# A change to a kernel

A Trainium2 kernel in raw Bass. Each change is traced through the code before it is run; then its result is given, and at the end why.

## The inputs

From the reference program:

~~~python
kernel_name = 'mk_gnn_resnorm_d4_gnn_r32_ee6f84'
~~~

The reference program's inputs, by name, type and shape:

~~~text
x: float32 [2048, 64]
src: int32 [65536]
dst: int32 [65536]
edge_attr_16: float32 [65536, 16]
L0_gnn_Wq: float32 [64, 64]
L0_gnn_bq: float32 [64]
L0_gnn_Wk: float32 [64, 64]
L0_gnn_bk: float32 [64]
L0_gnn_Wv: float32 [64, 64]
L0_gnn_bv: float32 [64]
L0_gnn_Wo: float32 [64, 64]
L0_gnn_bo: float32 [64]
L0_gnn_pos_enc: float32 [125, 4, 16]
L1_gnn_W_l: float32 [64, 64]
L1_gnn_b_l: float32 [64]
L1_gnn_W_r: float32 [64, 64]
L1_gnn_b_r: float32 [64]
L1_gnn_W_e: float32 [64, 16]
L1_gnn_att: float32 [1, 8, 8]
L1_gnn_bias: float32 [64]
L1_gnn_gamma: float32 [64]
L1_gnn_beta: float32 [64]
L2_gnn_W1: float32 [128, 128]
L2_gnn_b1: float32 [128]
L2_gnn_W2: float32 [128, 64]
L2_gnn_b2: float32 [64]
L3_gnn_w_neigh: float32 [64, 64]
L3_gnn_w_self: float32 [64, 64]
L3_gnn_b_self: float32 [64]
~~~

## The kernel

This version passes the check below. Parts that the changes do not touch are left out, as marked.

~~~python
import concourse.bass as bass
from concourse import mybir
from contextlib import ExitStack
F32 = mybir.dt.float32
BF16 = mybir.dt.bfloat16
I32 = mybir.dt.int32
ALU = mybir.AluOpType
ACT = mybir.ActivationFunctionType
AX = mybir.AxisListType
N = 2048
E = 65536
C = 64
P = 128
NB = N // P
G = 4
# ... lines 16 to 22 stand in the diff
H1, D1 = 8, 8
ED = 16
HID = 128
NG = P // H1
KG = NQ * G // NG
TL = KG * P
IXQ = 4
# ... lines 30 to 32 left out
SLOTS = 2
GS = 4
def build(nc, io, out):
    ctx = ExitStack()
    with ctx:
        def sb(name, shape, dt=F32):
            return ctx.enter_context(nc.sbuf_tensor(name, shape, dt))
        sems = {}
        def S(name):
            if name not in sems:
                sems[name] = ctx.enter_context(nc.semaphore(name))
            return sems[name]
        xl_dram = nc.dram_tensor("xl_table", (N, C), F32, kind="Internal").ap()
# ... lines 46 to 52 stand in the diff
        col_i = sb("col_i", [P, NT], I32)
        col_f = sb("col_f", [P, NT])
        part_i = sb("part_i", [P, 1], I32)
        part_f = sb("part_f", [P, 1])
# ... lines 57 to 74 left out
        sq = sb("sq", [P, NB * HID])
# ... lines 76 to 78 left out
        nrm = sb("nrm", [P, NB * H1])
        xT = sb("xT", [C + 1, N])
        aggT = sb("aggT", [P, N])
        tab3 = sb("tab3", [P, 3, NB * HID], BF16)
        cnt = sb("cnt", [P, NB])
# ... lines 84 to 89 stand in the diff
        cqb = sb("cqb", [P, NT])
        bqb = sb("bqb", [P, NT])
        selF = sb("selF", [P, NT])
        begun = sb("begun", [P, NT])
# ... lines 94 to 110 stand in the diff
        attn = sb("attn", [P, G * H0])
        atr = [sb(f"atr{s}", [P, G * ED]) for s in range(GS)]
        atT = [sb(f"atT{s}", [G * ED, P]) for s in range(SLOTS)]
        lg = sb("lg", [P, NQ * G * H1])
# ... lines 115 to 119 left out
        dst_f, src_f, k_f, i_f = (keyT[:, k * EC:(k + 1) * EC] for k in range(4))
        idrow = [lgT[:, k * 3 * EC // 2:(k + 1) * 3 * EC // 2].bitcast(BF16) for k in range(2)]
        idb0 = [lgT[:, (2 + k) * 3 * EC // 2:(3 + k) * 3 * EC // 2].bitcast(BF16) for k in range(GS)]
# ... lines 123 to 127 left out
        ps = ctx.enter_context(nc.psum_tensor("ps", [P, 8, 512], F32))
        acc = ps[:, 0:4, :].rearrange("p a b -> p (a b)")
        top = ps[:, 4:8, :].rearrange("p a b -> p (a b)")
        kv = [ps[:, 4 + s, :] for s in range(SLOTS)]
        ga = [ps[:, 6 + s, :] for s in range(SLOTS)]
        halves = ((0, P), (P, NT - P))
        def split(ap, width):
            return ap.rearrange("p (b c) -> p b c", c=width)
        def done(eng, name, m):
            if isinstance(m, int) and m < 0:
                return
            eng.wait_ge(S(name), m + 1)
        def steps(eng, body):
            for s in range(GS):
                body(s, s, 0)
# ... lines 143 to 148 stand in the diff
                seen[name] = seen.get(name, 0) + 1
                eng.wait_ge(S(name), seen[name])
# ... lines 151 to 153 left out
        def _(sp):
            wait_next = counted(sp)
            def load(dst, src, name):
                sp.dma_start(dst, src).then_inc(S(name), 16)
# ... lines 158 to 176 left out
            for dst, src in weights:
                load(dst, src, "w_in")
            def bring_ids(layer, q, s, dst, width):
                done(sp, f"{layer}_ohT", q - GS)
                load(dst, ids_dram[bass.ds(q, 1), 0:width].to_broadcast([P, width]), f"{layer}_ids{s}")
            wait_next("idrow_made")
# ... lines 183 to 221 stand in the diff
                sp.wait_ge(S(name), 16 * n)
        @block.gpsimd
        def _(pool):
            wait_next = counted(pool)
            pool.iota(col_i[:, :], pattern=[[1, NT]], base=0, channel_multiplier=0).then_inc(S("iota"), 1)
            pool.iota(part_i[:, :], pattern=[[0, 1]], base=0, channel_multiplier=1).then_inc(S("iota"), 1)
            pool.memset(ident[:, :], 0.0).then_inc(S("pool_set"), 1)
            pool.memset(gmask[:, :], 1.0).then_inc(S("pool_set"), 1)
            pool.wait_ge(S("pool_set"), 2)
            pool.affine_select(out=ident[:, :], in_=ident[:, :], compare_op=ALU.not_equal, fill=1.0, base=0,
                               pattern=[[-1, P]], channel_multiplier=1).then_inc(S("ident"), 1)
            pool.affine_select(out=gmask[:, :], in_=gmask[:, :], compare_op=ALU.is_ge, fill=0.0, base=0,
                               pattern=[[-ED, G]], channel_multiplier=1).then_inc(S("pool_set"), 1)
            pool.wait_ge(S("pool_set"), 3)
            pool.affine_select(out=gmask[:, :], in_=gmask[:, :], compare_op=ALU.is_ge, fill=0.0, base=ED - 1,
                               pattern=[[ED, G]], channel_multiplier=-1).then_inc(S("gmask"), 1)
            def gather(layer, table, dst, used):
# ... lines 239 to 278 stand in the diff
            gather("l3", x3_dram, slim, "l3_sum")
        @block.tensor
        def _(pe):
            wait_next = counted(pe)
            def transpose_nodes(src, width, made):
                for b in range(NB):
                    last = pe.transpose(top[0:width, b * P:(b + 1) * P], src(b), ident[:, :])
                last.then_inc(S(made), 1)
            def project(dst, lhs, weight, width, name=None, start=True, stop=True):
                for b in range(NB):
                    last = pe.matmul(dst(b), lhs[:, b * P:(b + 1) * P], weight, start=start, stop=stop,
                                     skip_group_check=True)
                if name:
                    last.then_inc(S(name), 1)
            def zero_sums():
                wait_next("sums_free")
                for k in range(4):
                    pe.matmul(ps[:, k, :], zeros[0:1, 0:P], zeros[0:1, :], start=True, stop=True,
                              skip_group_check=True)
            def block_of(q):
                return pe.value_load(btab[0:1, bass.ds(q, 1)], min_val=0, max_val=NB - 1)
            def take_targets(layer, q, s, width, used):
# ... lines 301 to 303 left out
                for j in range(G):
                    for part in range(3):
                        last = pe.matmul(ga[s % SLOTS][:, j * width:(j + 1) * width],
                                         ohT[s % SLOTS][:, j * P:(j + 1) * P],
                                         tab3[:, part, bass.ds(b * width, width)], start=part == 0, stop=part == 2)
                last.then_inc(S(f"{layer}_ga"), 1)
            def sum_rows(layer, q, s, rhs, width, wait_rows):
                b = block_of(q)
                wait_rows()
                done(pe, f"{layer}_oh", q)
                for j in range(G):
# ... lines 315 to 330 stand in the diff
                for r, ids in enumerate((dst_f, k_f, i_f)):
# ... lines 332 to 338 stand in the diff
                pe.transpose(ps[0:C, 0, k * C:(k + 1) * C], wraw[:, k * C:(k + 1) * C], ident[0:C, 0:C])
            pe.matmul(ps[0:G * ED, 1, 0:C], weraw[:, :], ident[0:C, 0:C],
# ... lines 341 to 344 left out
            project(lambda b: acc[:, b * C:(b + 1) * C], xT, wq[:, :], C)
            pe.matmul(ps[0:NI, 2, 0:2 * C], xT[:, 0:NI], wkv[:, :], start=True, stop=True).then_inc(S("qkv_ps"), 1)
            wait_next("tables_made")
            zero_sums()
            def take_sources(q, s):
                done(pe, "l0_ohT", q)
# ... lines 351 to 370 stand in the diff
            wait_next("aggT_made")
            project(lambda b: acc[:, b * C:(b + 1) * C], aggT[0:C, :], wo[:, :], C, "proj_ps")
# ... lines 373 to 375 left out
            project(lambda b: acc[:, b * P:(b + 1) * P], xT, wlr[:, :], P, "proj_ps")
            def take1(q, s, i):
                pe.wait_ge(S(f"l1_attr{s}"), i * 16 + 16)
                done(pe, "l1_z", q - SLOTS)
                pe.nop(nofuse=True)
                pe.transpose(ga[s % SLOTS][0:G * ED, 2 * P:3 * P], atr[s][:, :], ident[:, :]).then_inc(S("l1_tr"), 1)
# ... lines 382 to 394 left out
            wait_next("xr_made")
# ... lines 396 to 417 left out
            for n, k in enumerate(range(0, KG, 4)):
                done(pe, "ex_out", n - 8)
                for j in range(4):
                    last = pe.transpose(ps[:, n % 8, j * P:(j + 1) * P], lgT[:, (k + j) * P:(k + j + 1) * P],
                                        ident[:, :])
                last.then_inc(S("ex_in"), 1)
# ... lines 424 to 431 stand in the diff
            project(lambda b: acc[:, b * P:(b + 1) * P], xT[0:C, :], w1a[:, :], P)
            project(lambda b: top[:, b * P:(b + 1) * P], xT, w1b[:, :], P, "proj_ps")
            zero_sums()
            take_targets("l2", 0, 0, HID, "l2_z")
            def step2(q, s, i):
                take_targets("l2", q + 1, (s + 1) % GS, HID, "l2_z")
                sum_rows("l2", q, s, lambda s, j: pay[s % SLOTS][:, j, :], HID, lambda: done(pe, "l2_relu", q))
            steps(pe, step2)
            wait_next("agg_made")
            transpose_nodes(lambda b: rows[:, b * P:(b + 1) * P], HID, "aggT_ps")
            wait_next("aggT_made")
            project(lambda b: acc[:, b * C:(b + 1) * C], aggT, w2[:, :], C, "proj_ps")
            wait_next("x_made")
# ... lines 445 to 452 stand in the diff
            transpose_nodes(lambda b: h[:, b, :], C, "aggT_ps")
            wait_next("aggT_made")
            for b in range(NB):
                pe.matmul(acc[:, b * C:(b + 1) * C], aggT[0:C, b * P:(b + 1) * P], wns[0:C, 0:C],
                          start=True, stop=False, skip_group_check=True)
                last = pe.matmul(acc[:, b * C:(b + 1) * C], xT[:, b * P:(b + 1) * P], wns[:, C:2 * C],
# ... lines 459 to 461 left out
        def _(act):
            wait_next = counted(act)
            def copy_banks(dst, width, ready, made):
                wait_next(ready)
# ... lines 466 to 471 stand in the diff
            copy_banks(xT, C, "xT_ps", "xT_made")
            root(nrm[:, 0:NB * H0], nrm[:, 0:NB * H0])
            root(nrm[0:NI, 0:H0], nrm[0:NI, 0:H0])
            root(nrm[0:KVOL, 0:H0], nrm[0:KVOL, 0:H0])
# ... lines 476 to 494 stand in the diff
                    done(act, "bank_in", bank)
                    act.activation(dst[:, k * P:(k + 4) * P], ps[:, bank % 8, :], ACT.Copy) \
# ... lines 497 to 500 left out
            for n, k in enumerate(range(0, KG, 4)):
                done(act, "ex_in", n)
# ... lines 503 to 516 stand in the diff
            copy_banks(aggT, C, "aggT_ps", "aggT_made")
            root(st2[:, :], st2[:, :])
        @block.vector
        def _(v):
            wait_next = counted(v)
            chain = [0]
            def link(ins):
                chain[0] += 1
                ins.then_inc(S("vector_chain"), 1)
                v.wait_ge(S("vector_chain"), chain[0])
            def over(vec, k):
                return vec[:, k:k + 1, :].to_broadcast([P, NB, C])
            def per_row(t, width=C):
                return t[:, :, None].to_broadcast([P, NB, width])
            v.memset(ones[:, :], 1.0)
# ... lines 532 to 539 stand in the diff
            link(v.tensor_single_scalar(notfirst[:, :], part_f[:, :], 0.0, op=ALU.is_gt))
            v.wait_ge(S("dst_in"), 16)
            link(v.tensor_single_scalar(blk[:, :], dst_i[:, 0:1], 7, op=ALU.arith_shift_right))
            link(v.tensor_copy(qc[:, 0:1], blk[:, :]))
            link(v.scalar_tensor_tensor(out=qc[:, 1:2], in0=qc[:, 0:1], scalar=notfirst[:, 0:1],
                                        in1=part_f[:, :], op0=ALU.mult, op1=ALU.add))
            v.tensor_scalar(begun[:, :], col_f[:, :], qc[:, 1:2], None, ALU.is_ge).then_inc(S("begun_made"), 1)
# ... lines 547 to 562 left out
            for k, (a, n) in enumerate(halves):
                last = v.tensor_tensor(qcol[0:n, 2 + k:3 + k], qcol[0:n, k:k + 1], ps[0:n, 1, k:k + 1], ALU.subtract)
            link(last)
            v.tensor_scalar(selF[:, :], cqb[:, :], part_f[:, 0:1], None, ALU.is_equal).then_inc(S("sel_made"), 1)
            link(v.tensor_scalar(qcol[:, 0:1], qcol[:, 2:3], float(P), None, ALU.mult))
# ... lines 568 to 585 stand in the diff
                link(v.tensor_scalar(dst_f[0:n, :], ps[0:n, 3 * k, :], qcol[0:n, k:k + 1], -1.0,
                                     ALU.subtract, ALU.max))
                v.tensor_single_scalar(idrow[k][0:n, 0:EC], dst_f[0:n, :], float(P), op=ALU.min)
                v.tensor_copy(idrow[k][0:n, EC:2 * EC], ps[0:n, 3 * k + 1, :])
                link(v.tensor_copy(idrow[k][0:n, 2 * EC:3 * EC], ps[0:n, 3 * k + 2, :]))
            v.memset(sq[:, 0:1], 0.0).then_inc(S("idrow_made"), 2)
            wait_next("wt_ps")
            v.tensor_copy(wlr[0:C, :], ps[0:C, 0, 0:2 * C])
            v.tensor_copy(wns[0:C, :], ps[0:C, 0, 2 * C:4 * C])
            v.wait_ge(S("gmask"), 1)
            for j in range(G):
                last = v.tensor_scalar(web[:, j, :], ps[0:G * ED, 1, 0:C], gmask[:, j:j + 1], None, ALU.mult)
            last.then_inc(S("wt_made"), 1)
            def normalise(dst, src, parts, heads):
# ... lines 600 to 612 left out
            def thirds(dst3, src, tmp):
                link(v.tensor_copy(dst3(0), src))
                link(v.tensor_tensor(tmp, src, dst3(0), ALU.subtract))
                link(v.tensor_copy(dst3(1), tmp))
                link(v.tensor_tensor(tmp, tmp, dst3(1), ALU.subtract))
                link(v.tensor_copy(dst3(2), tmp))
            normalise(tab[:, 0:NB * C], hf, P, NB * H0)
# ... lines 620 to 647 stand in the diff
                v.tensor_tensor(pay[s % SLOTS][:, :, 0:C].rearrange("p j (h d) -> p j h d", d=D0),
# ... lines 649 to 656 stand in the diff
                link(v.tensor_tensor(h[:, :, :], h[:, :, :], per_row(st1), ALU.subtract))
                link(v.tensor_tensor(split(sq[:, 0:NB * C], C), h[:, :, :], h[:, :, :], ALU.mult))
                link(v.reduce_sum(st2[:, :], split(sq[:, 0:NB * C], C), AX.X))
                v.tensor_scalar(st2[:, :], st2[:, :], 1.0 / C, 1e-5, ALU.mult, ALU.add).then_inc(S("square_sum"), 1)
                wait_next("root")
                link(v.reciprocal(st3[:, :], st2[:, :]))
                if gamma is None:
                    v.tensor_tensor(dst, h[:, :, :], per_row(st3), ALU.mult).then_inc(S("x_made"), 1)
# ... lines 665 to 670 left out
            accb = split(acc, P)
            v.tensor_copy(cnt[:, :], accb[:, :, C])
            v.tensor_copy(h[:, :, :], accb[:, :, 0:C]).then_inc(S("agg_made"), 1)
# ... lines 674 to 677 left out
            link(v.tensor_tensor(h[:, :, :], split(acc[:, 0:NB * C], C), over(vecs, VBO), ALU.add))
            link(v.scalar_tensor_tensor(out=h[:, :, :], in0=x[:, :, :], scalar=2.0, in1=h[:, :, :],
                                        op0=ALU.mult, op1=ALU.add))
            norm(x[:, :, :])
            wait_next("proj_ps")
            v.tensor_copy(split(rows[:, 0:NB * C], C), accb[:, :, 0:C]).then_inc(S("xl_made"), 1)
            link(v.tensor_copy(split(tab[:, 0:NB * C], C), accb[:, :, C:P]))
# ... lines 685 to 694 stand in the diff
                done(v, "l1_lky", q)
                v.tensor_tensor(split(wgt[:, :], C), split(lky[:, :], C),
                                vecs[:, VATT:VATT + 1, :].to_broadcast([P, G, C]), ALU.mult) \
                    .then_inc(S("l1_wgt"), 1)
                done(v, "l1_wgt", q)
                v.reduce_sum(lg[:, bass.ds(q * G * H1, G * H1)], split(wgt[:, :], D1), AX.X).then_inc(S("l1_lg"), 1)
# ... lines 701 to 708 left out
            v.tensor_tensor(by_tile(run[:, :]), lg[:, :].rearrange("p (g k h) -> p g k h", g=NG, h=H1),
                            by_group(pen[:, 0:NQ * G]), ALU.add).then_inc(S("l1_logits"), 1)
# ... lines 711 to 753 left out
            for k in range(2):
                last = v.tensor_copy(carry[:, k:k + 1], ps[:, 4 + k, 0:1])
            link(last)
            scan_right(lgT[:, :], carry[:, 0:1])
            link(v.tensor_copy(keyT[:, :], run[:, :]))
            scan_left(keyT[:, :], carry[:, 1:2])
            v.tensor_tensor(lgT[:, :], lgT[:, :], run[:, :], ALU.subtract).then_inc(S("shift_made"), 1)
# ... lines 761 to 767 stand in the diff
                v.tensor_tensor(pay[s % SLOTS][:, :, 0:C].rearrange("p j (h d) -> p j h d", d=D1),
# ... lines 769 to 775 stand in the diff
            link(v.reciprocal(den, den))
            v.tensor_copy(h[:, :, :], accb[:, :, 0:C])
            link(v.memset(sq[:, 0:1], 0.0))
            hh = h[:, :, :].rearrange("p b c -> p (b c)")
            link(v.tensor_tensor(split(hh, D1), split(hh, D1), den[:, :, None].to_broadcast([P, NB * H1, D1]),
                                 ALU.mult))
            link(v.tensor_tensor(h[:, :, :], h[:, :, :], over(vecs, VBIAS), ALU.add))
            link(v.tensor_tensor(h[:, :, :], h[:, :, :], x[:, :, :], ALU.add))
            norm(None, gamma=True)
            link(v.tensor_tensor(h[:, :, :], h[:, :, :], x[:, :, :], ALU.add))
            norm(x[:, :, :])
            wait_next("proj_ps")
            v.tensor_copy(rows[:, 0:NB * HID], acc).then_inc(S("a_made"), 1)
            link(v.tensor_copy(tab, top))
# ... lines 790 to 800 stand in the diff
            done(v, "l2_sum", NQ - 1)
            v.wait_ge(S("a_out"), 16)
            v.tensor_copy(rows[:, 0:NB * HID], acc).then_inc(S("agg_made"), 1)
            link(v.tensor_tensor(h[:, :, :], over(vecs, VB2), per_row(cnt), ALU.mult))
            wait_next("proj_ps")
            link(v.tensor_tensor(h[:, :, :], h[:, :, :], split(acc[:, 0:NB * C], C), ALU.add))
            link(v.tensor_tensor(h[:, :, :], h[:, :, :], per_row(rdeg), ALU.mult))
            link(v.tensor_tensor(h[:, :, :], h[:, :, :], x[:, :, :], ALU.add))
            norm(x[:, :, :])
            v.memset(sq[:, 0:1], 0.0).then_inc(S("sums_free"), 1)
            def step3(q, s, i):
                onehot("l3", q, s)
            steps(v, step3)
            done(v, "l3_sum", NQ - 1)
            v.tensor_tensor(h[:, :, :], accb[:, :, 0:C], per_row(rdeg), ALU.mult).then_inc(S("agg_made"), 1)
            wait_next("proj_ps")
            v.wait_ge(S("x3_out"), 16)
            link(v.tensor_tensor(h[:, :, :], split(acc[:, 0:NB * C], C), x[:, :, :], ALU.add))
# ... lines 819 to 823 left out
def kernel(**inputs):
# ... lines 825 to 829 left out
    arrays, io = {}, {}
    for name in _INS:
        a = _np.ascontiguousarray(inputs[name])
        arrays[f"in_{name}_dram"] = a
        io[name] = nc.dram_tensor(f"in_{name}_dram", a.shape, _mybir.dt.from_np(a.dtype), kind="ExternalInput").ap()
# ... lines 835 to 838 left out
~~~

## The check

Each version is built for the chip and then run in the instruction-level simulator with its race detector on. The run must end, and the outputs must be finite and agree with the reference within bounds. A version can fail by a data race, a semaphore race, a deadlock, NaN or inf, wrong values, a read of memory that it has not written, or a refusal by the build. The simulator fills memory that was never written with NaN and refuses most reads of bytes that still belong to an earlier tile.

## Change 1, to the kernel above

~~~diff
--- before.py
+++ after.py
@@ -16,7 +16,7 @@
 EC = G * P
 NCH = E // EC
 NQ = NCH + NB
-NT = NQ + 2
+NT = NQ + 4
 KVOL = 125
 NI = -(-N // KVOL)
 H0, D0 = 4, 16
@@ -46,7 +46,7 @@
         a_dram = nc.dram_tensor("a_table", (N, HID), F32, kind="Internal").ap()
         x3_dram = nc.dram_tensor("x3_table", (N, C), F32, kind="Internal").ap()
         ids_dram = nc.dram_tensor("step_ids", (NT, 3 * EC), BF16, kind="Internal").ap()
-        spill_dram = nc.dram_tensor("xl_rows", (P, NQ, G * C), F32, kind="Internal").ap()
+        spill_dram = nc.dram_tensor("xl_rows", (P, NCH, G * C), F32, kind="Internal").ap()
         ident = sb("ident", [P, P])
         ones = sb("ones", [P, P])
         zeros = sb("zeros", [1, 512])
@@ -84,6 +84,9 @@
         rdeg = sb("rdeg", [P, NB])
         kvn = sb("kvn", [NI, 2 * C])
         kvn3 = sb("kvn3", [NI, 3, 2 * C], BF16)
+        kvs = sb("kvs", [3 * NI, 2 * C], BF16)
+        dst4 = sb("dst4", [P, GS * G])
+        mod_ni = sb("mod_ni", [3 * NI, 2])
         pos3 = sb("pos3", [KVOL, 3, C], BF16)
         blk = sb("blk", [P, 1], I32)
         qc = sb("qc", [P, 2])
@@ -94,17 +97,22 @@
         qcol = sb("qcol", [P, 4])
         btab = sb("btab", [P, NT], I32)
         ctab = sb("ctab", [P, NT], I32)
-        srcI = sb("srcI", [P, (NQ + IXQ) * G], I32)
+        srcI = sb("srcI", [P, (NCH + IXQ) * G], I32)
+        qtab = sb("qtab", [1, NCH], I32)
         dstK = sb("dstK", [P, NT * G])
         dstL = sb("dstL", [P, NT * G])
         pen = sb("pen", [P, NT * G])
         idx = [sb(f"idx{s}", [P, IXQ * G], I32) for s in range(2)]
         idb = [sb(f"idb{s}", [P, EC], BF16) for s in range(GS)]
-        gat = [sb(f"gat{s}", [P, G, HID]) for s in range(GS)]
+        ring = sb("ring", [P, GS * G * HID])
+        gat = [ring[:, s * G * HID:(s + 1) * G * HID].rearrange("p (j c) -> p j c", j=G) for s in range(GS)]
         g64 = [gat[s][:, 0:G // 2, :].rearrange("p j c -> p (j c)") for s in range(GS)]
         oh = [sb(f"oh{s}", [P, G, P]) for s in range(SLOTS)]
         ohT = [sb(f"ohT{s}", [P, 3 * EC], BF16) for s in range(SLOTS)]
         pay = [sb(f"pay{s}", [P, G, HID]) for s in range(SLOTS)]
+        pay3 = [sb(f"pay3{s}", [P, 3, G, C + H1], BF16) for s in range(SLOTS)]
+        ohb = [oh[s][:, 0:G // 2, :].bitcast(BF16).rearrange("p a (b n) -> p (a b) n", n=P) for s in range(SLOTS)]
+        rest = sb("rest", [P, G, C + H1])
         prod = sb("prod", [P, G * HID])
         lky = sb("lky", [P, G * C])
         wgt = sb("wgt", [P, G * C])
@@ -143,6 +151,8 @@
             with eng.Fori(1, NQ // GS) as i:
                 for s in range(GS):
                     body(i * GS + s, s, i)
+        def first(q):
+            return isinstance(q, int) and q == 0
         def counted(eng):
             seen = {}
             def wait_next(name):
@@ -183,39 +193,42 @@
             load(ids_dram[0:P, :], idrow[0], "ids_out")
             load(ids_dram[P:NT, :], idrow[1][0:NT - P, :], "ids_out")
             sp.wait_ge(S("ids_out"), 32)
+            wait_next("kvn_made")
+            for k in range(3):
+                load(kvs[k * NI:(k + 1) * NI, :], kvn3[:, k, :], "kvs_in")
             steps(sp, lambda q, s, i: bring_ids("l0", q, s, idb0[s], 3 * EC))
             bring_ids("l0", NQ, 0, idb0[0], 3 * EC)
             wait_next("xl_made")
             load(xl_dram.rearrange("(b p) c -> p b c", p=P), split(rows[:, 0:NB * C], C), "xl_out")
             wait_next("steps_made")
-            attrs = io["edge_attr_16"].rearrange("(c j p) k -> p c j k", j=G, p=P)
-            def attr(q, s, i):
-                c = sp.value_load(ctab[0:1, bass.ds(q, 1)], min_val=0, max_val=NCH - 1)
-                done(sp, "l1_tr", q - GS)
-                load(atr[s].ap().rearrange("p (o j k) -> p o j k", o=1, j=G), attrs[:, bass.ds(c, 1), :, :],
-                     f"l1_attr{s}")
-            def attr_and_spill(q, s, i):
-                attr(q, s, i)
-                bring_ids("l1", q, s, idb[s][:, :], EC)
-                sp.wait_ge(S(f"l1_rows{s}"), i * 16 * G + 16 * G)
-                load(spill_dram[:, bass.ds(q, 1), :].rearrange("p o c -> p (o c)"), g64[s], f"l1_spill{s}")
-            steps(sp, attr_and_spill)
-            attr(NQ, 0, NQ // GS)
-            bring_ids("l1", NQ, 0, idb[0][:, :], EC)
+            def chunks(body):
+                for s in range(GS):
+                    body(s, s, 0)
+                with sp.Fori(1, NCH // GS) as i:
+                    for s in range(GS):
+                        body(i * GS + s, s, i)
+            def arrived(layer, s, i):
+                sp.wait_ge(S(f"{layer}_rows{s}"), i * 16 * G + 16 * G)
+                sp.sem_inc(S(f"{layer}_here"), 1)
+            def keep(c, s, i):
+                arrived("l1", s, i)
+                load(spill_dram[:, bass.ds(c, 1), :].rearrange("p o c -> p (o c)"), g64[s], f"l1_spill{s}")
+            chunks(keep)
             for s in range(GS):
-                sp.wait_ge(S(f"l1_spill{s}"), 16 * NQ // GS)
+                sp.wait_ge(S(f"l1_spill{s}"), 16 * NCH // GS)
             wait_next("l1_logits")
             def respill(q, s, i):
+                c = sp.value_load(ctab[0:1, bass.ds(q, 1)], min_val=0, max_val=NCH - 1)
                 done(sp, "l1b_pay", q - GS)
-                load(g64[s], spill_dram[:, bass.ds(q, 1), :].rearrange("p o c -> p (o c)"), f"l1b_rows{s}")
+                load(g64[s], spill_dram[:, bass.ds(c, 1), :].rearrange("p o c -> p (o c)"), f"l1b_rows{s}")
             steps(sp, respill)
             wait_next("a_made")
             load(a_dram.rearrange("(b p) c -> p b c", p=P), split(rows[:, 0:NB * HID], HID), "a_out")
-            steps(sp, lambda q, s, i: bring_ids("l2", q, s, idb[s][:, :], EC))
-            bring_ids("l2", NQ, 0, idb[0][:, :], EC)
+            chunks(lambda c, s, i: arrived("l2", s, i))
             for _ in range(3):
                 wait_next("x_made")
             load(x3_dram.rearrange("(b p) c -> p b c", p=P), x[:, :, :], "x3_out")
+            chunks(lambda c, s, i: arrived("l3", s, i))
             wait_next("x_made")
             load(out.rearrange("(b p) c -> p b c", p=P), x[:, :, :], "result_out")
             for name, n in (("result_out", 1), ("ids_out", 2), ("xl_out", 1), ("a_out", 1), ("x3_out", 1)):
@@ -239,40 +252,56 @@
                 def turn(t):
                     for u in range(2):
                         for r in range(IXQ):
-                            q = (2 * t + u) * IXQ + r
-                            s = r % GS
+                            c = (2 * t + u) * IXQ + r
+                            early = isinstance(c, int) and c < GS
                             if r == 0:
                                 pool.wait_ge(S(f"{layer}_idx"), 2 * t + u + 1)
                             if r == IXQ - 1:
-                                if not (isinstance(t, int) and u == 0):
+                                if not early:
                                     for z in range(GS):
                                         pool.wait_ge(S(f"{layer}_rows{z}"), (2 * t + u) * (16 * G * IXQ // GS))
                                 pool.tensor_copy(idx[1 - u][:, :],
                                                  srcI[:, bass.ds(((2 * t + u) + 1) * IXQ * G, IXQ * G)]) \
                                     .then_inc(S(f"{layer}_idx"), 1)
-                            done(pool, used, q - GS)
-                            if layer == "l1" and not (isinstance(t, int) and u == 0):
-                                pool.wait_ge(S(f"l1_spill{s}"), (2 * t + u) * 16)
+                            if not early:
+                                first = pool.value_load(qtab[0:1, bass.ds(c - GS + 1, 1)], min_val=1, max_val=NQ)
+                                pool.wait_ge(S(used), first)
+                                if layer == "l1":
+                                    pool.wait_ge(S(f"l1_spill{r}"), (2 * t + u) * 16)
                             pool.nop(nofuse=True)
                             for j in range(G):
-                                pool.indirect_dma_start(dst(s, j), None, table[:, :],
+                                pool.indirect_dma_start(dst(r, j), None, table[:, :],
                                                         bass.IndirectOffsetOnAxis(
                                                             idx[u][:, r * G + j:r * G + j + 1], 0)) \
-                                    .then_inc(S(f"{layer}_rows{s}"), 16)
+                                    .then_inc(S(f"{layer}_rows{r}"), 16)
                 if layer != "l1":
                     last = f"l{int(layer[1]) - 1}"
-                    pool.wait_ge(S(f"{last}_idx"), NQ // IXQ + 1)
+                    pool.wait_ge(S(f"{last}_idx"), NCH // IXQ + 1)
                 pool.tensor_copy(idx[0][:, :], srcI[:, 0:IXQ * G]).then_inc(S(f"{layer}_idx"), 1)
                 turn(0)
-                with pool.Fori(1, NQ // (2 * IXQ)) as t:
+                with pool.Fori(1, NCH // (2 * IXQ)) as t:
                     turn(t)
+            def onehots(layer):
+                def step(q, s, i):
+                    if s == 0:
+                        done(pool, f"{layer}_oh", q - 1)
+                        pool.tensor_copy(dst4[:, :], dstL[:, bass.ds(q * G, GS * G)]).then_inc(S(f"{layer}_dst4"), 1)
+                        pool.wait_ge(S(f"{layer}_dst4"), i + 1)
+                    done(pool, f"{layer}_sum", q - SLOTS)
+                    for j in range(G):
+                        last = pool.tensor_scalar(ohb[s % SLOTS][:, j, :], col_f[:, 0:P],
+                                                  dst4[:, s * G + j:s * G + j + 1], None, ALU.is_equal)
+                    last.then_inc(S(f"{layer}_oh"), 1)
+                steps(pool, step)
             def wide(s, j):
                 return gat[s][:, j, :]
             def slim(s, j):
                 return g64[s][:, j * C:(j + 1) * C]
             wait_next("steps_made")
+            onehots("l0")
             pool.wait_ge(S("xl_out"), 16)
             gather("l1", xl_dram, slim, "l1_z")
+            onehots("l1b")
             pool.wait_ge(S("a_out"), 16)
             gather("l2", a_dram, wide, "l2_z")
             pool.wait_ge(S("x3_out"), 16)
@@ -315,16 +344,27 @@
                     last = pe.matmul(acc[:, bass.ds(b * P, width)], oh[s % SLOTS][:, j, :], rhs(s, j),
                                      start=False, stop=True, skip_group_check=True)
                 last.then_inc(S(f"{layer}_sum"), 1)
+            def sum_thirds(layer, q, s, width):
+                b = block_of(q)
+                done(pe, f"{layer}_lo", q)
+                done(pe, f"{layer}_oh", q)
+                for j in range(G):
+                    for part in range(3):
+                        last = pe.matmul(acc[:, bass.ds(b * P, width)], ohb[s % SLOTS][:, j, :],
+                                         pay3[s % SLOTS][:, part, j, 0:width], start=False, stop=True,
+                                         skip_group_check=True)
+                last.then_inc(S(f"{layer}_sum"), 1)
             wait_next("begun_made")
             pe.matmul(ps[:, 0, 0:NT], ones[:, :], begun[:, :], start=True, stop=True)
             for k, (a, n) in enumerate(halves):
                 last = pe.matmul(ps[0:n, 1, k:k + 1], begun[:, a:a + n], ones[:, 0:1], start=True, stop=True)
             last.then_inc(S("begun_ps"), 1)
             wait_next("sel_made")
-            for r, ids in enumerate((src_f, dst_f)):
-                for j in range(G):
-                    last = pe.matmul(ps[:, r * G + j, 0:NT], ids[:, j * P:(j + 1) * P], selF[:, :],
-                                     start=True, stop=True)
+            wait_next("ident")
+            pe.matmul(ps[0:1, 2, 0:NCH], qc[:, 1:2], ident[:, :], start=True, stop=True)
+            for j in range(G):
+                pe.transpose(ps[:, j // 4, j * P:(j + 1) * P], src_f[:, j * P:(j + 1) * P], ident[:, :])
+                last = pe.matmul(ps[:, G + j, 0:NT], dst_f[:, j * P:(j + 1) * P], selF[:, :], start=True, stop=True)
             last.then_inc(S("ids_ps"), 1)
             wait_next("steps_made")
             for k, (a, n) in enumerate(halves):
@@ -332,7 +372,6 @@
                     last = pe.matmul(ps[0:n, 3 * k + r, :], selF[:, a:a + n], ids, start=True, stop=True)
             last.then_inc(S("idrow_ps"), 1)
             wait_next("idrow_made")
-            wait_next("ident")
             pe.wait_ge(S("w_in"), 16 * NW)
             pe.wait_ge(S("x_in"), 16)
             for k in range(4):
@@ -351,20 +390,22 @@
                 done(pe, "l0_kv", q - SLOTS)
                 for j in range(G):
                     o = kv[s % SLOTS][:, j * HID:(j + 1) * HID]
-                    for part in range(3):
-                        pe.matmul(o, ohT[s % SLOTS][0:NI, 2 * EC + j * P:2 * EC + (j + 1) * P], kvn3[:, part, :],
-                                  start=part == 0, stop=False, skip_group_check=True)
+                    pe.matmul(o, ohT[s % SLOTS][0:3 * NI, 2 * EC + j * P:2 * EC + (j + 1) * P], kvs[:, :],
+                              start=True, stop=False, skip_group_check=True)
                     for part in range(3):
                         last = pe.matmul(o[:, 0:C], ohT[s % SLOTS][0:KVOL, EC + j * P:EC + (j + 1) * P],
                                          pos3[:, part, :], start=False, stop=part == 2, skip_group_check=True)
                 last.then_inc(S("l0_src"), 1)
             take_targets("l0", 0, 0, C, "l0_prod")
+            pe.wait_ge(S("kvs_in"), 48)
             take_sources(0, 0)
             def step0(q, s, i):
                 take_targets("l0", q + 1, (s + 1) % GS, C, "l0_prod")
                 take_sources(q + 1, (s + 1) % GS)
-                sum_rows("l0", q, s, lambda s, j: pay[s % SLOTS][:, j, 0:C + 1], C + 1, lambda: done(pe, "l0_pay", q))
+                if not first(q):
+                    sum_thirds("l0", q - 1, s - 1, C + 1)
             steps(pe, step0)
+            sum_thirds("l0", NQ - 1, GS - 1, C + 1)
             done(pe, "l0_kv", NQ)
             wait_next("agg_made")
             transpose_nodes(lambda b: h[:, b, :], C, "aggT_ps")
@@ -424,8 +465,10 @@
             done(pe, "ex_out", KG // 4 - 1)
             zero_sums()
             def step1b(q, s, i):
-                sum_rows("l1b", q, s, lambda s, j: pay[s % SLOTS][:, j, 0:C + H1], C + H1, lambda: done(pe, "l1b_pay", q))
+                if not first(q):
+                    sum_thirds("l1b", q - 1, s - 1, C + H1)
             steps(pe, step1b)
+            sum_thirds("l1b", NQ - 1, GS - 1, C + H1)
             wait_next("x_made")
             transpose_nodes(lambda b: x[:, b, :], C, "xT_ps")
             wait_next("xT_made")
@@ -445,8 +488,9 @@
             transpose_nodes(lambda b: x[:, b, :], C, "xT_ps")
             zero_sums()
             def step3(q, s, i):
-                sum_rows("l3", q, s, lambda s, j: g64[s][:, j * C:(j + 1) * C], C,
-                         lambda: pe.wait_ge(S(f"l3_rows{s}"), i * 16 * G + 16 * G))
+                c = pe.value_load(ctab[0:1, bass.ds(q, 1)], min_val=0, max_val=NCH - 1)
+                sum_rows("l3", q, s, lambda s, j: ring[:, bass.ds(c % GS * (G * HID) + j * C, C)], C,
+                         lambda: pe.wait_ge(S("l3_here"), c + 1))
             steps(pe, step3)
             wait_next("xT_made")
             wait_next("agg_made")
@@ -466,6 +510,25 @@
                 for k in range(4):
                     last = act.activation(dst[0:width, k * 512:(k + 1) * 512], ps[0:width, 4 + k, :], ACT.Copy)
                 last.then_inc(S(made), 1)
+            def split_rows(layer, q, s, width):
+                done(act, f"{layer}_pay", q)
+                done(act, f"{layer}_sum", q - SLOTS)
+                act.activation(pay3[s % SLOTS][:, 0, :, 0:width], pay[s % SLOTS][:, :, 0:width], ACT.Copy) \
+                    .then_inc(S(f"{layer}_hi"), 1)
+                done(act, f"{layer}_rest", q)
+                act.activation(pay3[s % SLOTS][:, 1, :, 0:width], rest[:, :, 0:width], ACT.Copy) \
+                    .then_inc(S(f"{layer}_mid"), 1)
+            def bring_ids(layer, q, s):
+                done(act, f"{layer}_ohT", q - GS)
+                act.dma_start(idb[s % GS][:, :], ids_dram[bass.ds(q, 1), 0:EC].to_broadcast([P, EC])) \
+                    .then_inc(S(f"{layer}_ids{s % GS}"), 16)
+            attrs_dram = io["edge_attr_16"].rearrange("(c j p) k -> p c j k", j=G, p=P)
+            def bring_attrs(q, s):
+                c = act.value_load(ctab[0:1, bass.ds(q, 1)], min_val=0, max_val=NCH - 1)
+                done(act, "l1_tr", q - GS)
+                act.dma_start(atr[s % GS].ap().rearrange("p (o j k) -> p o j k", o=1, j=G),
+                              attrs_dram[:, bass.ds(c, 1), :, :]).then_inc(S(f"l1_attr{s % GS}"), 16)
+            AHEAD = GS - 1
             def root(dst, src):
                 wait_next("square_sum")
                 act.activation(dst, src, ACT.Sqrt).then_inc(S("root"), 1)
@@ -476,19 +539,31 @@
             def keys_values(q, s, i):
                 done(act, "l0_src", q)
                 done(act, "l0_pay", q - GS)
-                act.activation(gat[s][:, :, :].rearrange("p j c -> p (j c)"), kv[s % SLOTS], ACT.Copy) \
+                act.activation(gat[s % GS], kv[s % SLOTS].rearrange("p (j c) -> p j c", j=G), ACT.Copy) \
                     .then_inc(S("l0_kv"), 1)
+                if not first(q):
+                    split_rows("l0", q - 1, s - 1, C)
             steps(act, keys_values)
-            keys_values(NQ, 0, NQ // GS)
+            keys_values(NQ, GS, NQ // GS)
             copy_banks(aggT, C, "aggT_ps", "aggT_made")
             root(st2[:, :], st2[:, :])
             copy_banks(xT, C, "xT_ps", "xT_made")
+            wait_next("steps_made")
+            for q in range(AHEAD):
+                bring_ids("l1", q, q)
+                bring_attrs(q, q)
             def attrs(q, s, i):
+                if s < GS:
+                    bring_ids("l1", q + AHEAD, s + AHEAD)
+                    bring_attrs(q + AHEAD, s + AHEAD)
                 done(act, "l1_tr", q)
                 done(act, "l1_ga", q - SLOTS)
                 act.activation(atT[s % SLOTS][:, :], ga[s % SLOTS][0:G * ED, 2 * P:3 * P], ACT.Copy).then_inc(S("l1_atT"), 1)
             steps(act, attrs)
-            attrs(NQ, 0, NQ // GS)
+            attrs(NQ, GS, NQ // GS)
+            for s in range(1, AHEAD):
+                act.wait_ge(S(f"l1_ids{s}"), 16 * NQ // GS + 16)
+                act.wait_ge(S(f"l1_attr{s}"), 16 * NQ // GS + 16)
             bank = 0
             for dst in (keyT, lgT):
                 for k in range(0, KG, 4):
@@ -503,14 +578,24 @@
                 act.activation(lg[:, :].rearrange("p (g k h) -> p k g h", g=NG, h=H1)[:, k:k + 4, :, :],
                                ps[:, n % 8, :].rearrange("p (k g h) -> p k g h", k=4, h=H1), ACT.Copy) \
                     .then_inc(S("ex_out"), 1)
+            def thirds1(q, s, i):
+                if not first(q):
+                    split_rows("l1b", q - 1, s - 1, C + H1)
+            steps(act, thirds1)
+            thirds1(NQ, GS, NQ // GS)
             root(st2[:, :], st2[:, :])
             root(st2[:, :], st2[:, :])
             copy_banks(xT, C, "xT_ps", "xT_made")
+            for q in range(AHEAD):
+                bring_ids("l2", q, q)
             def relu(q, s, i):
+                bring_ids("l2", q + AHEAD, s + AHEAD)
                 done(act, "l2_z", q)
                 act.activation(pay[s % SLOTS][:, :, :], pay[s % SLOTS][:, :, :], ACT.Relu) \
                     .then_inc(S("l2_relu"), 1)
             steps(act, relu)
+            for s in range(1, AHEAD):
+                act.wait_ge(S(f"l2_ids{s}"), 16 * NQ // GS + 16)
             copy_banks(aggT, HID, "aggT_ps", "aggT_made")
             root(st2[:, :], st2[:, :])
             copy_banks(xT, C, "xT_ps", "xT_made")
@@ -532,8 +617,9 @@
             v.memset(zeros[:, :], 0.0)
             for w in (xT[C:C + 1, :],):
                 v.memset(w, 1.0)
-            v.memset(pay[0][:, :, C:C + 1], 1.0)
-            v.memset(pay[1][:, :, C:C + 1], 1.0)
+            for s in range(SLOTS):
+                v.memset(pay3[s][:, 0, :, C:C + 1], 1.0)
+                v.memset(pay3[s][:, 1:3, :, C:C + 1], 0.0)
             v.wait_ge(S("iota"), 2)
             v.tensor_copy(col_f[:, :], col_i[:, :])
             link(v.tensor_copy(part_f[:, :], part_i[:, :]))
@@ -568,18 +654,23 @@
             link(v.tensor_scalar(qcol[0:NT - P, 1:2], qcol[0:NT - P, 3:4], float(P), None, ALU.mult))
             wait_next("ids_ps")
             for j in range(G):
-                v.tensor_copy(split(srcI[:, 0:NT * G], G)[:, :, j], ps[:, j, 0:NT])
+                v.tensor_copy(split(srcI[:, 0:NCH * G], G)[:, :, j], ps[:, 0, j * P:(j + 1) * P])
                 last = v.tensor_copy(split(dstK[:, :], G)[:, :, j], ps[:, G + j, 0:NT])
             link(last)
             link(v.tensor_tensor(split(dstL[:, :], G), split(dstK[:, :], G),
                                  bqb[:, :, None].to_broadcast([P, NT, G]), ALU.subtract))
-            v.memset(srcI[:, NT * G:(NQ + IXQ) * G], 0)
+            v.memset(srcI[:, NCH * G:(NCH + IXQ) * G], 0)
+            v.tensor_copy(qtab[:, :], ps[0:1, 2, 0:NCH])
+            link(v.tensor_scalar(mod_ni[:, 0:1], part_f[0:3 * NI, :], float(NI), -float(NI), ALU.is_ge, ALU.mult))
+            link(v.tensor_scalar(mod_ni[:, 1:2], part_f[0:3 * NI, :], 2.0 * NI, -float(NI), ALU.is_ge, ALU.mult))
+            link(v.tensor_tensor(mod_ni[:, 0:1], mod_ni[:, 0:1], mod_ni[:, 1:2], ALU.add))
+            link(v.tensor_tensor(mod_ni[:, 0:1], mod_ni[:, 0:1], part_f[0:3 * NI, :], ALU.add))
             v.tensor_single_scalar(pen[:, :], dstL[:, :], 0.0, op=ALU.is_ge)
             link(v.tensor_single_scalar(prod[:, 0:0 + 512], dstL[:, 0:512], float(P), op=ALU.is_lt))
             link(v.tensor_tensor(pen[:, 0:512], pen[:, 0:512], prod[:, 0:512], ALU.mult))
-            rest = NT * G - 512
-            link(v.tensor_single_scalar(prod[:, 0:rest], dstL[:, 512:NT * G], float(P), op=ALU.is_lt))
-            link(v.tensor_tensor(pen[:, 512:NT * G], pen[:, 512:NT * G], prod[:, 0:rest], ALU.mult))
+            more = NT * G - 512
+            link(v.tensor_single_scalar(prod[:, 0:more], dstL[:, 512:NT * G], float(P), op=ALU.is_lt))
+            link(v.tensor_tensor(pen[:, 512:NT * G], pen[:, 512:NT * G], prod[:, 0:more], ALU.mult))
             v.tensor_scalar(pen[:, :], pen[:, :], -1.0, BIG, ALU.add, ALU.mult).then_inc(S("steps_made"), 1)
             wait_next("idrow_ps")
             for k, (a, n) in enumerate(halves):
@@ -620,28 +711,47 @@
             thirds(lambda k: tab3[:, k, 0:NB * C], tab[:, 0:NB * C], sq[:, 0:NB * C])
             normalise(kvn[:, 0:C], kvn[:, 0:C], NI, H0)
             thirds(lambda k: kvn3[:, k, :], kvn[:, :], sq[0:NI, 0:2 * C])
+            v.memset(sq[:, 0:1], 0.0).then_inc(S("kvn_made"), 1)
             normalise(pos[:, :], pos[:, :], KVOL, H0)
             thirds(lambda k: pos3[:, k, :], pos[:, :], sq[0:KVOL, 0:C])
             v.memset(sq[:, 0:1], 0.0).then_inc(S("tables_made"), 1)
             v.memset(sq[:, 1:2], 0.0).then_inc(S("sums_free"), 1)
-            def onehot_T(layer, q, s, i, used, ids, width=EC):
+            def onehot_T(layer, q, s, i, used, ids):
                 for name in used:
                     done(v, name, q - SLOTS)
                 v.wait_ge(S(f"{layer}_ids{s}"), i * 16 + 16)
-                v.tensor_scalar(ohT[s % SLOTS][:, 0:width], ids, part_f[:, 0:1], None, ALU.is_equal) \
-                    .then_inc(S(f"{layer}_ohT"), 1)
+                o = ohT[s % SLOTS]
+                if layer != "l0":
+                    v.tensor_scalar(o[:, 0:EC], ids, part_f[:, 0:1], None, ALU.is_equal) \
+                        .then_inc(S(f"{layer}_ohT"), 1)
+                    return
+                v.tensor_scalar(o[:, 0:2 * EC], ids[:, 0:2 * EC], part_f[:, 0:1], None, ALU.is_equal)
+                v.tensor_scalar(o[0:3 * NI, 2 * EC:3 * EC], ids[0:3 * NI, 2 * EC:3 * EC], mod_ni[:, 0:1], None,
+                                ALU.is_equal).then_inc(S(f"{layer}_ohT"), 1)
+            def lowest(layer, q, s, width):
+                def one():
+                    done(v, f"{layer}_hi", q)
+                    v.tensor_tensor(rest[:, :, 0:width], pay[s % SLOTS][:, :, 0:width],
+                                    pay3[s % SLOTS][:, 0, :, 0:width], ALU.subtract).then_inc(S(f"{layer}_rest"), 1)
+                def two():
+                    done(v, f"{layer}_mid", q)
+                    v.tensor_tensor(pay3[s % SLOTS][:, 2, :, 0:width], rest[:, :, 0:width],
+                                    pay3[s % SLOTS][:, 1, :, 0:width], ALU.subtract).then_inc(S(f"{layer}_lo"), 1)
+                return one, two
             def onehot(layer, q, s):
                 done(v, f"{layer}_sum", q - SLOTS)
                 v.tensor_tensor(oh[s % SLOTS][:, :, :], col_f[:, None, 0:P].to_broadcast([P, G, P]),
                                 dstL[:, bass.ds(q * G, G)][:, :, None].to_broadcast([P, G, P]), ALU.is_equal) \
                     .then_inc(S(f"{layer}_oh"), 1)
             def step0(q, s, i):
-                onehot_T("l0", q + 1, (s + 1) % GS, i + (s + 1) // GS, ("l0_ga", "l0_src"), idb0[(s + 1) % GS], 3 * EC)
-                onehot("l0", q, s)
+                onehot_T("l0", q + 1, (s + 1) % GS, i + (s + 1) // GS, ("l0_ga", "l0_src"), idb0[(s + 1) % GS])
+                one, two = lowest("l0", q - 1, s - 1, C)
                 done(v, "l0_ga", q)
                 done(v, "l0_kv", q)
                 v.tensor_tensor(split(prod[:, 0:G * C], C), split(ga[s % SLOTS][:, 0:G * C], C), gat[s][:, :, 0:C],
                                 ALU.mult).then_inc(S("l0_prod"), 1)
+                if not first(q):
+                    one()
                 done(v, "l0_prod", q)
                 v.reduce_sum(attn[:, :], split(prod[:, 0:G * C], D0), AX.X).then_inc(S("l0_attn"), 1)
                 done(v, "l0_attn", q)
@@ -649,8 +759,12 @@
                                 gat[s][:, :, C:2 * C].rearrange("p j (h d) -> p j h d", d=D0),
                                 split(attn[:, :], H0)[:, :, :, None].to_broadcast([P, G, H0, D0]), ALU.mult) \
                     .then_inc(S("l0_pay"), 1)
-            onehot_T("l0", 0, 0, 0, ("l0_ga", "l0_src"), idb0[0], 3 * EC)
+                if not first(q):
+                    two()
+            onehot_T("l0", 0, 0, 0, ("l0_ga", "l0_src"), idb0[0])
             steps(v, step0)
+            for part in lowest("l0", NQ - 1, GS - 1, C):
+                part()
             def norm(dst, gamma=None):
                 link(v.reduce_sum(st1[:, :], h[:, :, :], AX.X))
                 link(v.tensor_single_scalar(st1[:, :], st1[:, :], 1.0 / C, op=ALU.mult))
@@ -685,10 +799,12 @@
             thirds(lambda k: tab3[:, k, 0:NB * C], tab[:, 0:NB * C], sq[:, 0:NB * C])
             v.memset(sq[:, 0:1], 0.0).then_inc(S("xr_made"), 1)
             def step1(q, s, i):
+                c = v.value_load(ctab[0:1, bass.ds(q, 1)], min_val=0, max_val=NCH - 1)
                 onehot_T("l1", q + 1, (s + 1) % GS, i + (s + 1) // GS, ("l1_ga",), idb[(s + 1) % GS][:, :])
                 done(v, "l1_ga", q)
-                v.wait_ge(S(f"l1_rows{s}"), i * 16 * G + 16 * G)
-                v.tensor_tensor(prod[:, 0:G * C], ga[s % SLOTS][:, 0:G * C], g64[s], ALU.add).then_inc(S("l1_z"), 1)
+                v.wait_ge(S("l1_here"), c + 1)
+                v.tensor_tensor(prod[:, 0:G * C], ga[s % SLOTS][:, 0:G * C],
+                                ring[:, bass.ds(c % GS * (G * HID), G * C)], ALU.add).then_inc(S("l1_z"), 1)
                 done(v, "l1_z", q)
                 v.scalar_tensor_tensor(out=lky[:, :], in0=prod[:, 0:G * C], scalar=0.2, in1=prod[:, 0:G * C],
                                        op0=ALU.mult, op1=ALU.max).then_inc(S("l1_lky"), 1)
@@ -761,7 +877,9 @@
             v.memset(sq[:, 0:1], 0.0).then_inc(S("sums_free"), 1)
             done(v, "ex_out", KG // 4 - 1)
             def step1b(q, s, i):
-                onehot("l1b", q, s)
+                one, two = lowest("l1b", q - 1, s - 1, C + H1)
+                if not first(q):
+                    one()
                 ex = lg[:, bass.ds(q * G * H1, G * H1)]
                 v.tensor_copy(pay[s % SLOTS][:, :, C:C + H1], split(ex, H1))
                 v.wait_ge(S(f"l1b_rows{s}"), i * 16 + 16)
@@ -769,7 +887,11 @@
                                 g64[s].rearrange("p (j h d) -> p j h d", j=G, d=D1),
                                 split(ex, H1)[:, :, :, None].to_broadcast([P, G, H1, D1]), ALU.mult) \
                     .then_inc(S("l1b_pay"), 1)
+                if not first(q):
+                    two()
             steps(v, step1b)
+            for part in lowest("l1b", NQ - 1, GS - 1, C + H1):
+                part()
             done(v, "l1b_sum", NQ - 1)
             den = sq[:, NB * C:NB * C + NB * H1]
             link(v.tensor_single_scalar(split(den, H1), accb[:, :, C:C + H1], 1e-16, op=ALU.add))
@@ -790,11 +912,13 @@
             thirds(lambda k: tab3[:, k, :], tab, sq[:, :])
             v.memset(sq[:, 0:1], 0.0).then_inc(S("sums_free"), 1)
             def step2(q, s, i):
+                c = v.value_load(ctab[0:1, bass.ds(q, 1)], min_val=0, max_val=NCH - 1)
                 onehot_T("l2", q + 1, (s + 1) % GS, i + (s + 1) // GS, ("l2_ga",), idb[(s + 1) % GS][:, :])
                 onehot("l2", q, s)
                 done(v, "l2_ga", q)
-                v.wait_ge(S(f"l2_rows{s}"), i * 16 * G + 16 * G)
-                v.tensor_tensor(pay[s % SLOTS][:, :, :], split(ga[s % SLOTS], HID), gat[s][:, :, :], ALU.add) \
+                v.wait_ge(S("l2_here"), c + 1)
+                v.tensor_tensor(pay[s % SLOTS][:, :, :], split(ga[s % SLOTS], HID),
+                                split(ring[:, bass.ds(c % GS * (G * HID), G * HID)], HID), ALU.add) \
                     .then_inc(S("l2_z"), 1)
             onehot_T("l2", 0, 0, 0, ("l2_ga",), idb[0][:, :])
             steps(v, step2)
~~~

### Trace

1. The diff in order.
 - NT becomes 148. spill_dram is indexed by chunk. kvs, dst4, mod_ni, qtab, pay3, ohb, rest and ring are new, and srcI shrinks.
 - sp: kvs loads, chunk loops, `l*_here` increments, and respill through ctab.
 - pool: gather per chunk with qtab waits, and one-hots for l0 and l1b.
 - PE: sum_thirds lagging one step, src transposes, a qc row, the kvs matmul, and ring reads in l3.
 - act: split_rows, ids and attribute DMAs from its queue.
 - v: ones and zeros in pay3, mod_ni, qtab, lowest(), and ring reads in l1 and l2.

2. Constants: EC=512, NCH=128, NQ=144, NT=148, NI=17, 3*NI=51, halves (0,128) and (128,20). dstL has 592 columns, so `more` is 80. srcI has 132*4=528 columns. The gather's last idx copy starts at 32*16=512 and ends at 528, inside.

3. Source ids. src_f has a chunk per partition. The transpose puts src_f[c, j*128+p] at ps[p, 0, j*128+c], and v copies it to srcI[p, c*4+j]. Bank 0 held the begun sums; `sel_made` comes after v has built selF from them. `wait_next("ident")` now stands before the first use of ident. Is bank 2 overwritten before the qtab copy? PE next writes banks 0-2 after `steps_made`, which follows that copy.

4. qtab holds qc[:,1], the first step of each chunk: chunk plus block of its first edge, and 0 for chunk 0. For chunk c, pool waits `used >= qtab[c-3]`, so every step below the first step of chunk c-3 is done, which covers all of chunk c-4, the previous user of slot c%4. For c=4 it reads qtab[1], at least 1; for c=127 it reads qtab[124], at most 144. No wait exceeds the steps available.

5. Rows semaphores. Each chunk adds 64 to rows{r}. sp waits i*64+64, then raises `here`. Can chunk c+4 add to rows{r} before that wait? It needs steps of chunk c finished, and those waited `here >= c+1`, after sp's wait. At r=3 pool waits rows_z >= (2t+u)*64. Slots 0-2 were already known at that value before their new DMAs, and slot 3 has none pending from this turn. The final idx count is 1+32=33=NCH//IXQ+1. The idx list is therefore not overwritten under a live DMA.

6. l1 spill. keep(c) loads after arrival; pool waits spill{r} >= (2t+u)*16 before refilling. The end wait is 16*128//4=512, which is 32 spills per slot. g64[s] starts at s*512 and is 256 wide, matching `ring[:, ds(c%GS*512, 256)]`. The l2 read is 512 wide from the same start, and l3 adds j*64. The largest end is 2048. ctab never decreases, so the `here` waits cannot ask backwards.

7. act's DMAs. Ids 0,1,2 are primed, and attrs(q) brings q+3, up to 146 < 148. `done(..., q+3-4)` waits for ohT(q-1), which v makes at step q-2 with nothing later from act needed, so no cycle. Slots 1 and 2 receive 37 loads, 592; the closing wait is 16*144/4+16=592. Slot 0 (q=144) is awaited by v's last onehot_T and PE's last take1. ids_dram reading by act: was its write finished? sp waited `ids_out` 32 before l0 ids, and act passed `l0_src`, which hangs on those ids. The same count holds for l2, where idb slots from l1 are all landed.

8. Thirds pipeline, q=1. v: one() waits hi(0), writes rest, then pay(1), then two() waits mid(0). act: hi(0) after pay(0), mid(0) after rest(0). Could rest be overwritten at q=2 while act still reads it? v waited mid(0) in two() at q=1. Could pay(2) overwrite pay(0) under act's read? v waited hi(0) at q=1. pay3 slot reuse: act waits sum(q-2) before hi, and v's lowest part comes after hi. At s=0 in the loop, s-1=-1 and -1%2=1, which is the parity of q-1. The last step 143 is handled by act's extra call with s=4, v's trailing parts and PE's trailing sum_thirds.

9. Does a wait cycle arise? At step q PE does targets and sources q+1, then waits lo(q-1). v's lo(q-1) needs ga(q), kv(q) and mid(q-1). PE produced ga(q) and src(q) at step q-1. act's kv(q) needs src(q) and pay(q-4), and its hi(q-1) needs sum(q-3). All are earlier. For l1b, v needs rows through sp, which waits pay(q-4). No loop closes.

10. Counts column. pay3 part 0 column 64 is 1.0 and parts 1-2 are 0, and act writes only 0:64 in l0, so the sum over three parts is 1. In l1b width 72 is written by all three parts before PE reads. The three bf16 terms keep the fp32 value closely.

11. One-hots on pool. dst4 is copied at s=0 after oh(q-1), and `dst4 >= i+1` precedes its use. Columns end at 140*4+16=576. ohb is written after sum(q-2). At the start of l1b the l0 reads are finished through `xl_out`. v's l2 use of oh comes after `l1b_sum` of 143. Pool touches SBUF only, and dst4 is read on the partitions its own core wrote.

12. kvs. Rows k*17.. hold part k by DMA; PE waits 48, and `kvn_made` orders the reads. mod_ni is p, p-17 or p-34 for the three ranges, so the one-hot repeats three times over partitions 0-50, and a single matmul adds the three parts. The first matmul starts the 128 columns and pos adds to 0:64. The next j's start clears bits only after that group ended.

13. gat by act: `gat[s % GS]` with s=4 is slot 0, free after pay(140). The l1b respill reads spill by ctab, after all 512s. Growth in SBUF is about 5 KB (pay3 3456, rest 1152, qtab 512, others small, srcI less); the total cannot be formed from the printed lines.

14. Weighing: no fault follows from the printed lines. The riskiest access is the ring read at `c % GS` against the refill by chunk c+4, closed by `pool.wait_ge(S(used), first)` with qtab[c+1]. What remains is the space total and the register expressions in the slices. The forecast is that it passes.

Verdict before the run: it passes the check (chance of passing: 80 in 100).

### Result

The version failed with a data race.

~~~text
RaceCondition: Single-core race (core 0)
WRITE(sq) without proper synchronization with prior op WRITE(sq) which is DVE instruction #91, but this WRITE is only synchronized with DVE instructions through #90.
Prior Instruction I-5664 : DVE Memset wait:S[vector_chain]>=49 out=[dt.float32@sq_set:[[2048, 128], [1, 1]]] mode=Const constant=0  update:S[kvn_made]++1
Current Instruction I-5665 : DVE TensorTensor out=[dt.float32@sq_set:[[2048, 125], [1, 64]]] in=[dt.float32@pos_set:[[64, 125], [1, 64]], dt.float32@pos_set:[[64, 125], [1, 64]]] op=AluOpType.mult  update:S[vector_chain]++1
~~~

## Trying a fix

The message names two Vector writes of `sq`. The prior one, I-5664, is DVE instruction #91: the new memset of `sq[:, 0:1]`, which raises `kvn_made`. The current one, I-5665, squares `pos` over 64 columns of 125 partitions in `normalise(pos[:, :], ...)`. Both name column 0. The last `link` waited for `vector_chain` at 49, so Vector is known complete only through #90. Before the change no memset stood there. Queue order supplies no completion wait, so Vector has to wait for `kvn_made` before it goes on; that keeps the signal for the `kvs` loads. The same slip is in `lowest`: `two()` for q-2 reads `rest`, and the next `one()` overwrites it. Its `hi` wait reaches back only to `pay(q-1)`, issued before that `two()`. A wait on the preceding `lo` closes it in both layers.

~~~diff
--- before.py
+++ after.py
@@ -713,4 +713,5 @@
             thirds(lambda k: kvn3[:, k, :], kvn[:, :], sq[0:NI, 0:2 * C])
             v.memset(sq[:, 0:1], 0.0).then_inc(S("kvn_made"), 1)
+            v.wait_ge(S("kvn_made"), 1)
             normalise(pos[:, :], pos[:, :], KVOL, H0)
             thirds(lambda k: pos3[:, k, :], pos[:, :], sq[0:KVOL, 0:C])
@@ -731,4 +732,5 @@
             def lowest(layer, q, s, width):
                 def one():
+                    done(v, f"{layer}_lo", q - 1)
                     done(v, f"{layer}_hi", q)
                     v.tensor_tensor(rest[:, :, 0:width], pay[s % SLOTS][:, :, 0:width],
~~~

The memset alone raises `kvn_made`, once, so a wait for 1 proves it complete before `pos` is squared. The new `lo` wait asks for q increments when `one()` handles q, all issued by earlier calls of `two()`; for q of 0 it is skipped. Neither wait can close a cycle, and no memory is added. A second fault in the long change, hidden because the run stopped early, is the main risk, with the space total already settled by the run having started. Chance of passing: 77 in 100.

The patched version passed the check.

The run confirms that the reported pair of writes is gone and that no other fault shows; the version was not run on a chip. `v.wait_ge(S("kvn_made"), 1)` cures the fault: the memset is complete before Vector writes `sq` again. The `lo` wait holds each `one()` until the preceding `two()` is complete. It was not tested alone, so the need for it is not proven.

## Why change 1 failed

The rule comes from the message: two writes by Vector to the same bytes need a wait or an explicit drain between them, and the order of the queue does not count as one. Before the change the last `link` inside `thirds` stood directly before `normalise(pos[:, :], pos[:, :], KVOL, H0)`, and that wait covered every earlier write of `sq`.

On a chip harm is unlikely. The Trainium skill's Vector page says the next operation normally starts after the pipe empties, and its stale cases are reads after writes. An inverted order would leave 0.0 in a column that `normalise` presumably goes on to use; its body is left out. This stays open; not run.

The trace in hindsight. Step 12 missed the fault. It says "`kvn_made` orders the reads", which is true but checks only the consumer of the signal. The instruction that carries it also writes `sq[:, 0:1]`, and the trace never followed the next Vector instruction. The printed neighbours differ: after `tables_made` stands a memset of `sq[:, 1:2]`, another column, while after `kvn_made` comes `normalise(pos...)`. The body of `normalise` is not printed, but `thirds(lambda k: pos3[:, k, :], pos[:, :], sq[0:KVOL, 0:C])` is, and there `sq` is the scratch.

Step 8 was also incomplete on `rest`. It closed act's read by the wait on mid, but `two()` reads `rest` too, and `one()` of the next step rewrites it. The patched version adds `done(v, f"{layer}_lo", q - 1)`. Whether the checker would report that pair was not run. Step 14 built its forecast of a pass on these steps, and the forecast was wrong.

The counts in step 7 hold: `attrs` and `relu` both bring ids up to q=146, below 148, and slots 1 and 2 receive 37 loads each.

To carry over. When a change adds a dummy memset only to carry a semaphore, treat its scratch write as a real write. Look at the next instructions that touch those bytes, on the same engine as well as on others, and see that a wait orders them after it.
